# A change to a kernel

A Trainium2 kernel in raw Bass. Each change is traced through the code before it is run; then its result is given, and at the end why.

## The inputs

From the reference program:

~~~python
kernel_name = 'mk_gnn_preln_d2_gnn_r8_a77a34'
~~~

The reference program's inputs, by name, type and shape:

~~~text
x: float32 [12500, 64]
src: int32 [412500]
dst: int32 [412500]
edge_attr_16: float32 [412500, 16]
L0_gnn_W: float32 [64, 64]
L0_gnn_b: float32 [64]
L1_gnn_W_l: float32 [64, 64]
L1_gnn_b_l: float32 [64]
L1_gnn_W_r: float32 [64, 64]
L1_gnn_b_r: float32 [64]
L1_gnn_W_e: float32 [16, 64]
L1_gnn_att: float32 [4, 16]
L1_gnn_bias: float32 [64]
L1_gnn_gamma: float32 [64]
L1_gnn_beta: float32 [64]
~~~

## The kernel

This version passes the check below. Parts that the changes do not touch are left out, as marked.

~~~python
import concourse.bass as bass
from concourse import mybir
from contextlib import ExitStack
F32 = mybir.dt.float32
BF16 = mybir.dt.bfloat16
I32 = mybir.dt.int32
I16 = mybir.dt.int16
ALU = mybir.AluOpType
ACT = mybir.ActivationFunctionType
AX = mybir.AxisListType
ENG = mybir.EngineType
N = 12500
E = 412500
C = 64
H = 4
HC = C // H
ED = 16
T = 128
GT = 8
SLOTS = 4
GE = GT * T
BODIES = -(-E // (SLOTS * GE))
GROUPS = BODIES * SLOTS
BLK = -(-(GROUPS * GT) // T)
TILES = BLK * T
NP, NJ = 125, 100
JC = 4
CHUNKS = NJ // JC
NW = N + T
CD = C + H
BIG = 1.0e38
SLOPE = 0.2
LN_EPS = 1e-5
BN_EPS = 1e-5
DEN_EPS = 1e-16
PARTS = 5
JP = NJ // PARTS
JE = 10
ENDS = NJ // JE
REAL = -(-E // T)
FG = 2 * SLOTS
K = 29
DW = 6
PIECES = [range(k, min(k + 5, K)) for k in range(0, K, 5)]
HI = -(-N // T)
FAST = -(-REAL // (FG * GT + K))
DENSE0 = FAST * FG * GT
DENSE = FAST * K
assert DENSE0 + DENSE <= TILES
def gnn_kernel(nc, x, src_cols, dst_rows, dst_cols, first_dst, last_dst, edge_rows, w0, b0, w_l, b_l, w_r, b_r, w_e,
               att, bias, gamma, beta, out):
    ctx = ExitStack()
    with ctx:
        def sb(name, shape, dt=F32):
            return ctx.enter_context(nc.sbuf_tensor(name, shape, dt))
        def pb(name, shape, dt=F32):
            return ctx.enter_context(nc.psum_tensor(name, shape, dt))
        def sem(name):
            return ctx.enter_context(nc.semaphore(name))
        def dram(name, shape, dt=F32):
            return nc.dram_tensor(name, shape, dt, kind="Internal").ap()
# ... lines 62 to 70 left out
        acc0 = arena[0:C, :]
# ... lines 72 to 74 left out
        cont = sb("cont", [CD, TILES], BF16)
        single_prev = sb("single_prev", [CD, TILES], BF16)
        wide = sb("wide", [CD, TILES], BF16)
        by_tiles = sb("by_tiles", [C + 1, TILES], BF16)
        place_row = by_tiles[GT * H:GT * H + 1, :].bitcast(I16)
# ... lines 80 to 83 left out
        RING = SLOTS * GT * C + 2 * GE + HI * 3 * C // 2
        assert RING >= sum(sizes.values())
        ring = sb("ring", [T, RING])
        offs, at = {}, 0
        for key, size in sizes.items():
            offs[key] = at
            at += size
        def piece(key):
            return ring[:, offs[key]:offs[key] + sizes[key]]
        gbuf = piece("g").rearrange("p (s t c) -> p s t c", s=SLOTS, t=GT)
# ... lines 94 to 112 left out
        before = sb("before", [H, GT])
        beforex = sb("beforex", [H, GT * H])
        keep = sb("keep", [CD, 2, 2, GT])
# ... lines 116 to 120 left out
        counts = hs_all[:, 0:T * HI // 2].bitcast(BF16)
        counts_w = hs_all[:, 0:T * HI // 2]
        lo_hot = hs_all[:, T * HI // 2:T * HI // 2 + T].bitcast(BF16).rearrange("p (b l) -> p b l", b=2)
        key_hot = small[:, :].bitcast(BF16).rearrange("p (b k) -> p b k", b=2)
# ... lines 125 to 134 left out
        zero1 = sb("zero1", [T, 1])
# ... lines 136 to 167 left out
        mean = sb("mean", [NP, NJ])
        rstd = sb("rstd", [NP, NJ])
        stat = sb("stat", [NP, 3, C])
        pa = sb("pa", [T, BLK])
        jb = sb("jb", [T, BLK])
        ps_g = pb("ps_g", [T, 2, GT * C])
        ps_s = pb("ps_s", [T, 2, GE])
        ps_x = pb("ps_x", [T, 2, 512])
        ps_e = ps_x[:, 0, :]
        built_to = [ps_x[:, :, 0:DW * HI // 2], ps_g[:, :, 0:DW * HI // 2]]
        dense_ps = ps_g[:, 0, 0:3 * C].rearrange("p (k c) -> p k c", k=3)
        dense_t = ps_g[:, 1, 0:T]
        rows_to = ps_g[:, 0, :]
        ext_ps = ps_g[:, 1, 0:GT * H]
        resc_ps = ps_g[0:CD, 1, T:T + GT]
        lt_ps = ps_e[0:GT * H, 0:T]
        tails_ps = ps_e[0:H, 2 * T:2 * T + GT]
        hist_ps = ps_e[0:GT * H, 3 * T:3 * T + 1]
        def blocks(ap):
            return ap.rearrange("p (b e) -> p b e", e=T)
# ... lines 188 to 210 left out
        def acc_to(c):
            return ps_s[0:NP, c % 2, GE // 2:GE // 2 + JC * C]
# ... lines 213 to 231 left out
        dstf_set, loc_set, start_set, flags_set = sem("dstf_set"), sem("loc_set"), sem("start_set"), sem("flags_set")
# ... lines 233 to 241 left out
        slot_free = sem("slot_free")
        oh_set = [sem("oh_set0"), sem("oh_set1")]
        summed = [sem("summed0"), sem("summed1")]
        lastsum_set, prior_set, joined_set, firsts_sb, firsts_set, acc_set = (
            [sem(f"{n}{k}") for k in range(2)] for n in
            ("lastsum_set", "prior_set", "joined_set", "firsts_sb", "firsts_set", "acc_set"))
        keep_set, drop_set = [sem("keep_set0"), sem("keep_set1")], [sem("drop_set0"), sem("drop_set1")]
        xsum_set, stage_in, split_a, split_v, acc_zero = (
            sem("xsum_set"), sem("stage_in"), sem("split_a"), sem("split_v"), sem("acc_zero"))
        src_in, low_set, keys_set, hot_set, built, zeroed, added = (
            sem("src_in"), sem("low_set"), sem("keys_set"), sem("hot_set"), sem("built"), sem("zeroed"), sem("added"))
        dense_made, part_set, half_set, dsum_set, dsum_t, dense_set = (
            sem("dense_made"), sem("part_set"), sem("half_set"), sem("dsum_set"), sem("dsum_t"), sem("dense_set"))
        gather_done, dense_done, ones_row = sem("gather_done"), sem("dense_done"), sem("ones_row")
        acc_t, x1_set, cent1_set, sq1_set = sem("acc_t"), sem("x1_set"), sem("cent1_set"), sem("sq1_set")
        h1_t, h1t_set, lr_ps, parts_set, rest_set, xl_kept, xr_kept = (
            sem("h1_t"), sem("h1t_set"), sem("lr_ps"), sem("parts_set"), sem("rest_set"), sem("xl_kept"), sem("xr_kept"))
        lr_out = [sem("lr_out0"), sem("lr_out1")]
        xrw_in = [sem(f"xrw_in{s}") for s in range(SLOTS)]
        edge_in = [sem(f"edge_in{s}") for s in range(SLOTS)]
# ... lines 262 to 272 left out
        N_CONST = 14
        N_W = 10 + GT
        COUNTS = -(-(NJ + 1) // GT)
        def wait(eng, s, value):
            if not isinstance(value, int) or value > 0:
                eng.wait_ge(s, value)
        def each_body(eng, body):
            body(0)
            with eng.Fori(1, BODIES - 1) as i:
                body(i)
            body(BODIES - 1)
        def behind(i, s, lag):
            g = i * SLOTS + s - lag
            if isinstance(i, int) and not 0 <= g < GROUPS:
                return None
            return g, (s - lag) % SLOTS, i + (s - lag) // SLOTS
        def chunks_of(q):
            return range(q * JP // JC, (q + 1) * JP // JC) if 0 <= q < PARTS else ()
        def in_registers(engine, row, start, count, largest):
            return nc.values_load_multi_w_load_instructions(
                row[0:1, bass.ds(start, count)], engines=[engine], min_val=0, max_val=largest,
                skip_runtime_bounds_check_because="dst holds node numbers, and the flag bounds the rest")[1]
        def tile_bases(engine, g):
            return in_registers(engine, base_row, g * GT, GT, N)
        def either(eng, engine, fast, general):
            eng.wait_ge(flags_set, 1)
            allowed = nc.values_load_multi_w_load_instructions(
                flag_i[0:1, 0:1], engines=[engine], min_val=0, max_val=1,
                skip_runtime_bounds_check_because="the flag is 0 or 1")[1][0]
            with eng.If(allowed == 1):
                fast()
            with eng.Else():
                general()
        def fast_bodies(eng, body):
            body(0)
            with eng.Fori(1, FAST - 1) as i:
                body(i)
            body(FAST - 1)
        def before_group(i, s):
            return None if isinstance(i, int) and i * FG + s == 0 else i * FG + s - 1
        def rounds(i, s):
            return i * (FG // SLOTS) + s // SLOTS + 1
        block = ctx.enter_context(nc.Block())
        @block.sync
        def _(sp):
# ... lines 318 to 322 left out
            def layer0(i):
                for s in range(SLOTS):
                    wait(sp, gathered[0][s], i * (16 * GT))
                    sp.dma_start(idx[:, s, :], src_cols[:, bass.ds((i * SLOTS + s) * GT, GT)]).then_inc(idx_in[0][s], 16)
            layer0(0)
            for q in range(PARTS):
# ... lines 329 to 335 left out
            sp.wait_ge(xsum_set, 1)
            sp.dma_start(stage[:, 0:HI - 1, :], agg_table[0:(HI - 1) * T, :].rearrange("(h l) c -> l h c", l=T)).then_inc(stage_in, 16)
            sp.dma_start(stage[0:N - (HI - 1) * T, HI - 1, :], agg_table[(HI - 1) * T:N, :]).then_inc(stage_in, 16)
            def fast0(i):
                for s in range(SLOTS if isinstance(i, int) and i == 0 else 0, FG):
                    wait(sp, gathered[0][s % SLOTS], (rounds(i, s) - 1) * (16 * GT))
                    sp.dma_start(idx[:, s % SLOTS, :], src_cols[:, bass.ds((i * FG + s) * GT, GT)]).then_inc(idx_in[0][s % SLOTS], 16)
                    if s == SLOTS:
                        wait(sp, keys_set, i)
                        sp.dma_start(src_d[:], src_cols[:, bass.ds(DENSE0 + i * K, K)]).then_inc(src_in, 16)
            def general0():
                with sp.Fori(1, BODIES - 1) as i:
                    layer0(i)
                layer0(BODIES - 1)
# ... lines 350 to 408 left out
            def gather(layer, n, s, rnd, table, ready, used):
                wait(pool, used, n - SLOTS + 1)
                pool.wait_ge(idx_in[layer][s], 16 * rnd)
                pool.wait_ge(*ready)
                pool.sem_inc(slot_free, 1)
                for t in range(GT):
                    g.indirect_dma_start(out=gbuf[:, s, t, :], out_offset=None, in_=table,
                                         in_offset=bass.IndirectOffsetOnAxis(ap=idx[:, s, t:t + 1], axis=0)
                                         ).then_inc(gathered[layer][s], 16)
            def gather0(n, s, rnd):
                gather(0, n, s, rnd, agg_table, (table_out, 16 * PARTS), summed[0])
# ... lines 420 to 428 left out
        def _(dve):
            v = nc.vector
            steps = [0]
            def link(ins):
                steps[0] += 1
                ins.then_inc(v_step, 1)
                dve.wait_ge(v_step, steps[0])
# ... lines 436 to 471 left out
            def count(k):
                n = min(GT, NJ + 1 - k * GT)
                at = slice(k * GT, k * GT + n)
                dve.wait_ge(found_in[k % 2], sum(16 * min(GT, NJ + 1 - r * GT) for r in range(k % 2, k + 1, 2)))
                wait(dve, counted, k)
                link(v.tensor_tensor(less[:, 0:n, :], found[:, k % 2, 0:n, :],
                                     node_f[:, at].unsqueeze(2).to_broadcast([NP, n, T]), ALU.is_lt))
                v.tensor_reduce(below[:, at], less[:, 0:n, :], AX.X, ALU.add).then_inc(counted, 1)
# ... lines 480 to 504 left out
            v.tensor_tensor(blocks(loc_b), blocks(dst_f), base.unsqueeze(2).to_broadcast([T, BLK, T]),
                            ALU.subtract).then_inc(loc_set, 1)
            v.memset(blocks(start_b)[:, :, 0:1], 0.0)
            link(v.tensor_tensor(blocks(start_b)[:, :, 1:T], blocks(dst_f)[:, :, 1:T], blocks(dst_f)[:, :, 0:T - 1],
# ... lines 509 to 536 left out
            link(v.tensor_scalar(equal_all[0:H, :], equal_all[0:H, :], 2 * BIG, -BIG, ALU.mult, ALU.add))
            v.tensor_tensor(chain, cont[0:H, :], equal_all[0:H, :], ALU.min).then_inc(flags_set, 1)
            for k in range(9, COUNTS):
                count(k)
            dve.wait_ge(counted, COUNTS)
            link(v.scalar_tensor_tensor(below[:], rowblk[:], float(T), below[:], ALU.mult, ALU.add))
            v.tensor_tensor(dinv[:], below[:, 1:NJ + 1], below[:, 0:NJ], ALU.subtract).then_inc(deg_set, 1)
            dve.wait_ge(root_set, 1)
            link(v.reciprocal(dinv[:], dinv[:]))
# ... lines 546 to 553 left out
            link(v.tensor_tensor(xs3, xs3, hs3, ALU.add))
            v.memset(stage[:, HI - 1, :], 0.0).then_inc(xsum_set, 1)
            dve.wait_ge(flags_set, 1)
            dve.wait_ge(loc_out, 16)
            dve.wait_ge(start_out, 16 * H)
            def onehot(layer, g, b):
                wait(dve, summed[layer], g - 1)
                v.tensor_tensor(oh[:, b, :, 0:T - 1], loc[:, bass.ds(g * GT, GT)].unsqueeze(2).to_broadcast([T, GT, T - 1]),
                                iota_b[:, 0:T - 1].unsqueeze(1).to_broadcast([T, GT, T - 1]), ALU.is_equal)
                v.tensor_copy(oh[:, b, :, T - 1], lastm[:, bass.ds(g * GT, GT)]).then_inc(oh_set[layer], 1)
            def windows(b, rows):
                return ps_s[0:rows, b, :].rearrange("p (t n) -> p t n", n=T)
            def carry_lasts(layer, w, b, rows):
                dve.wait_ge(summed[layer], w + 1)
                v.tensor_copy(lastsum[0:rows, b, 1:GT + 1], windows(b, rows)[:, :, T - 1])
                v.tensor_copy(lastsum[0:rows, b, 0:1], lastsum[0:rows, 1 - b, GT:GT + 1]).then_inc(lastsum_set[layer], 1)
            def carry_wide(layer, w, b, rows):
                dve.wait_ge(lastsum_set[layer], w + 1)
                v.tensor_tensor(windows(b, rows)[:, :, T - 1], windows(b, rows)[:, :, T - 1], wide[0:rows, bass.ds(w * GT, GT)],
                                ALU.mult).then_inc(firsts_set[layer], 1)
            def carry_drop(layer, w, b, rows):
                dve.wait_ge(drop_set[layer], w + 1)
                dve.wait_ge(lastsum_set[layer], w + 1)
                v.tensor_tensor(joined[0:rows, :], keep[0:rows, b, 1, :], lastsum[0:rows, b, 0:GT],
                                ALU.mult).then_inc(prior_set[layer], 1)
            def carry_own(layer, w, b, rows):
                dve.wait_ge(prior_set[layer], w + 1)
                v.tensor_tensor(joined[0:rows, :], joined[0:rows, :], windows(b, rows)[:, :, 0], ALU.add).then_inc(joined_set[layer], 1)
            def carry_scan(layer, w, b, rows):
                dve.wait_ge(joined_set[layer], w + 1)
                wait(dve, firsts_sb[layer], w)
                v.tensor_tensor_scan(firsts[0:rows, b, :], keep[0:rows, b, 0, :], joined[0:rows, :],
                                     firsts[0:rows, 1 - b, GT - 1:GT], ALU.mult, ALU.add).then_inc(firsts_sb[layer], 1)
            def carry_firsts(layer, w, b, rows):
                dve.wait_ge(firsts_sb[layer], w + 1)
                v.tensor_copy(windows(b, rows)[:, :, 0], firsts[0:rows, b, :]).then_inc(firsts_set[layer], 1)
            def carry0(w, b):
                at = bass.ds(w * GT, GT)
                v.scalar_tensor_tensor(keep[0:C, b, 0, :], cont[0:C, at], 0.0, single_prev[0:C, at],
                                       ALU.is_gt, ALU.mult).then_inc(keep_set[0], 1)
                carry_lasts(0, w, b, C)
                dve.wait_ge(keep_set[0], w + 1)
                v.scalar_tensor_tensor(keep[0:C, b, 1, :], cont[0:C, at], 0.0, keep[0:C, b, 0, :],
                                       ALU.is_gt, ALU.subtract).then_inc(drop_set[0], 1)
                carry_wide(0, w, b, C)
                carry_drop(0, w, b, C)
                carry_own(0, w, b, C)
                carry_scan(0, w, b, C)
                carry_firsts(0, w, b, C)
            def split_table():
                for h in range(2):
                    at = slice(h * HI // 2, (h + 1) * HI // 2)
                    dve.wait_ge(split_a, h + 1)
                    v.tensor_tensor(stage[:, at], stage[:, at], table3[:, at, 0, :], ALU.subtract).then_inc(split_v, 1)
                for h in range(2):
                    at = slice(h * HI // 2, (h + 1) * HI // 2)
                    dve.wait_ge(split_a, h + 3)
                    dve.wait_ge(split_v, h + 1)
                    v.tensor_tensor(table3[:, at, 2, :], stage[:, at], table3[:, at, 1, :], ALU.subtract).then_inc(split_v, 1)
            def keys(i):
                dve.wait_ge(src_in, 16 * (i + 1))
                v.tensor_scalar(lo_i[:], src_d[:], T - 1, None, ALU.bitwise_and).then_inc(low_set, 1)
                v.tensor_scalar(hi_i[:], src_d[:], T.bit_length() - 1, None, ALU.arith_shift_right).then_inc(low_set, 1)
                dve.wait_ge(low_set, 2 * i + 2)
                v.tensor_copy(lo_f[:], lo_i[:])
                v.scalar_tensor_tensor(key_f[:], loc[:, bass.ds(DENSE0 + i * K, K)], float(HI), hi_i[:],
                                       ALU.mult, ALU.add).then_inc(keys_set, 1)
                dve.wait_ge(keys_set, i + 1)
            def hot(i, k):
                wait(dve, built, i * K + k - (1 if k > 0 else 0))
                v.tensor_scalar(lo_hot[:, k % 2, :], iota_b[:], lo_f[:, k:k + 1], None, ALU.is_equal)
                v.tensor_scalar(key_hot[:, k % 2, :], iota_k[:], key_f[:, k:k + 1], None, ALU.is_equal).then_inc(hot_set, 1)
            def add_counts(i, k, place):
                to = counts[:, bass.ds(place, DW * HI)].rearrange("p (h e) -> p h e", h=2)
                dve.wait_ge(zeroed, 2 * i + 2)
                dve.wait_ge(built, i * K + k + 1)
                wait(dve, added, i * K + k)
                v.tensor_tensor(to, to, built_to[k % 2], ALU.add).then_inc(added, 1)
            def dense_rows(i):
                dve.wait_ge(part_set, i + 1)
                v.tensor_tensor(part3, dense_ps[:, 1, :], part3, ALU.add).then_inc(half_set, 1)
                dve.wait_ge(half_set, i + 1)
                wait(dve, dsum_t, i)
                v.tensor_tensor(dsum[:, C:2 * C], dense_ps[:, 0, :], part3, ALU.add).then_inc(dsum_set, 1)
            def dense_add(i):
                first = in_registers(ENG.DVE, base_row, DENSE0 + i * K, 1, N)[0]
                to = acc0b[:, bass.ds(first, T)]
                dve.wait_ge(acc_zero, 1)
                wait(dve, dense_set, i)
                dve.wait_ge(dsum_t, i + 1)
                v.tensor_tensor(to, to, dense_t[C:2 * C, :], ALU.add).then_inc(dense_set, 1)
            def fast0(i):
                first, last = (isinstance(i, int) and i == at for at in (0, FAST - 1))
                for s in range(FG):
                    onehot(0, i * FG + s, s % 2)
                    w = before_group(i, s)
                    if w is not None:
                        carry0(w, (s - 1) % 2)
                    if s == 0:
                        if first:
                            split_table()
                            keys(0)
                        else:
                            dense_rows(i - 1)
                    if s < len(PIECES):
                        piece = PIECES[s]
                        places = in_registers(ENG.DVE, place_row, i * K + piece[0], len(piece), (T - DW) * HI)
                        for k in piece:
                            hot(i, k)
                            if k == 1 and not first:
                                dense_add(i - 1)
                            if k > piece[0]:
                                add_counts(i, k - 1, places[k - 1 - piece[0]])
                        add_counts(i, piece[-1], places[-1])
                    elif s == len(PIECES) and not last:
                        keys(i + 1)
            def fast_loop():
                fast_bodies(dve, fast0)
                carry0(FAST * FG - 1, 1)
                dense_rows(FAST - 1)
                dense_add(FAST - 1)
                dve.wait_ge(dense_set, FAST)
                dve.sem_inc(dense_done, 1)
            def layer0(i, s):
                n, w = behind(i, s, 0), behind(i, s, 1)
                if n is not None:
                    onehot(0, n[0], s % 2)
                if w is not None:
                    carry0(w[0], w[1] % 2)
            def general_loop():
                each_body(dve, lambda i: [layer0(i, s) for s in range(SLOTS)])
                layer0(BODIES, 0)
                dve.sem_inc(dense_done, 1)
            either(dve, ENG.DVE, fast_loop, general_loop)
            dve.wait_ge(gather_done, 1)
            v.memset(h_turn[C:C + 1], 1.0).then_inc(ones_row, 1)
            def add_sums(q):
                for c in chunks_of(q):
                    dve.wait_ge(acc_t, c + 1)
                    for k in range(JC):
                        j = c * JC + k
                        last = v.scalar_tensor_tensor(xs3[:, j, :], acc_to(c)[:, k * C:(k + 1) * C], dinv[:, j:j + 1],
                                                      xs3[:, j, :], ALU.mult, ALU.add)
                    last.then_inc(x1_set, 1)
            def centre(q):
                at = slice(q * JP, (q + 1) * JP)
                dve.wait_ge(x1_set, (q + 1) * JP // JC)
                link(v.tensor_reduce(mean[:, at], xs3[:, at, :], AX.X, ALU.add))
                link(v.tensor_scalar(mean[:, at], mean[:, at], 1.0 / C, None, ALU.mult))
                v.tensor_tensor(hs3[:, at, :], xs3[:, at, :], mean[:, at].unsqueeze(2).to_broadcast([NP, JP, C]),
                                ALU.subtract).then_inc(cent1_set, 1)
            def variance(q):
                at = slice(q * JP, (q + 1) * JP)
                dve.wait_ge(sq1_set, q + 1)
                link(v.tensor_reduce(rstd[:, at], squares1[:, q % 2], AX.X, ALU.add))
                v.tensor_scalar(rstd[:, at], rstd[:, at], 1.0 / C, None, ALU.mult).then_inc(var_set, 1)
            def normed(q):
                at = slice(q * JP, (q + 1) * JP)
                dve.wait_ge(std_set, q + 2)
                link(v.reciprocal(rstd[:, at], rstd[:, at]))
                dve.wait_ge(cent1_set, q + 1)
                v.scalar_tensor_tensor(hs3[:, at, :], hs3[:, at, :], 0.0, rstd[:, at].unsqueeze(2).to_broadcast([NP, JP, C]),
                                       ALU.max, ALU.mult).then_inc(h_set, 1)
            def split_xr(c):
                b = c % 2
                xr_ps = ps_g[0:NP, b, :].rearrange("p (j k) -> p j k", j=JC)[:, :, C:2 * C]
                dve.wait_ge(parts_set, 3 * c + 2)
                v.tensor_tensor(xr_rest[:, b], xr_ps, xr_parts[:, b, :, 0, :], ALU.subtract).then_inc(rest_set, 1)
                dve.wait_ge(parts_set, 3 * c + 3)
                dve.wait_ge(rest_set, c + 1)
                v.tensor_tensor(xr_parts[:, b, :, 2, :], xr_rest[:, b], xr_parts[:, b, :, 1, :],
                                ALU.subtract).then_inc(xr_kept, 1)
            for q in range(PARTS + 2):
                if q < PARTS:
# ... lines 728 to 736 left out
            def one_hot_t(n, s, rnd):
                dve.wait_ge(edge_in[s], 48 * (rnd + 1))
                wait(dve, g_made, n - 1)
                v.tensor_scalar(oht[:, s % 2, :], locr[:, s, :], part_f[:, 0:1], None, ALU.is_equal).then_inc(oht_set, 1)
# ... lines 741 to 743 left out
            def layer1(i, s):
# ... lines 745 to 764 left out
                if z is not None:
                    at = bass.ds(z * GT, GT)
                    dve.wait_ge(ext_made, 2 * z + 2)
                    wait(dve, summed[1], z - 1)
                    v.tensor_tensor(keep[:, zb, 0, :], resc_ps, single_prev[:, at], ALU.mult).then_inc(keep_set[1], 1)
                    w8 = ext_ps.rearrange("p (t h) -> p t h", t=GT)
                    v.tensor_copy(msg[:, zb, :, C:CD], w8)
                    dve.wait_ge(keep_set[1], z + 1)
                    v.tensor_tensor(keep[:, zb, 1, :], resc_ps, keep[:, zb, 0, :], ALU.subtract).then_inc(drop_set[1], 1)
                    v.tensor_tensor(msg[:, zb, :, 0:C].rearrange("p t (h c) -> p t h c", h=H),
                                    gbuf[:, zs].rearrange("p t (h c) -> p t h c", h=H),
# ... lines 776 to 821 left out
                if y is not None:
                    dve.wait_ge(segmax_set, y + 1)
                    v.tensor_tensor(diff[:, T:T + 1], hist[:], segmax[:, 0:1], ALU.subtract)
                    v.tensor_tensor(diff[:, 0:T], lt_ps, segmax[:], ALU.subtract).then_inc(diff_set, 1)
                if n is not None:
                    dve.wait_ge(prod_set, n + 1)
# ... lines 828 to 831 left out
            def num(c):
                return ps_s[0:NP, c % 2, :].rearrange("p (k e) -> p k e", k=2)[:, :, 0:JE // 2 * CD].rearrange(
                    "p k (j d) -> p k j d", d=CD)
            def rden_of(c):
                return rden[:, c % 2].rearrange("p (k j) h -> p k j h", k=2)
# ... lines 837 to 855 left out
            def sum_squares(q):
                dve.wait_ge(sq_set, q + 1)
                v.tensor_reduce(sq_sum[:, q, :], sq[:, q % 2, :].rearrange("p (j c) -> p c j", c=C), AX.X,
                                ALU.add).then_inc(sqsum_set, 1)
            for q in range(PARTS):
                at = slice(q * JP, (q + 1) * JP)
                v.tensor_tensor(y3[:, at, :], y3[:, at, :], stat[:, 0, :].unsqueeze(1).to_broadcast([NP, JP, C]),
                                ALU.subtract).then_inc(cent_set, 1)
                if q > 0:
                    sum_squares(q - 1)
            sum_squares(PARTS - 1)
            dve.wait_ge(sqsum_ps, 1)
            v.tensor_scalar(stat[:, 2, :], ps_g[0:NP, 1, 0:C], 1.0 / N, None, ALU.mult).then_inc(var_set, 1)
            dve.wait_ge(std_set, PARTS + 2)
            link(v.reciprocal(stat[:, 2, :], stat[:, 2, :]))
            link(v.tensor_tensor(stat[:, 2, :], stat[:, 2, :], gam_s[:], ALU.mult))
            def finish(q):
                at = slice(q * JP, (q + 1) * JP)
                dve.wait_ge(gelu_set, q + 1)
                v.tensor_tensor(hs3[:, at, :], y3[:, at, :], xs3[:, at, :], ALU.add).then_inc(y_done, 1)
# ... lines 876 to 883 left out
        def _(act):
# ... lines 885 to 890 left out
            for to, vec in ((b0_s, b0), (bias_s, bias), (gam_s, gamma), (bet_s, beta)):
                act.dma_start(to[:], vec.partition_broadcast(NP)).then_inc(w_in, 16)
            act.dma_start(att_s[:], att.rearrange("h c -> (h c)").partition_broadcast(T)).then_inc(w_in, 16)
            act.wait_ge(consts_set, N_CONST)
# ... lines 895 to 899 left out
            for c in range(CHUNKS):
                act.wait_ge(h_t, c + 1)
                wait(act, lin_ps, c - 1)
                a.activation(h_turn[0:C, c % 2].rearrange("p k q -> p (k q)"), ps_s[0:C, c % 2, 0:JC * NP],
                             ACT.Copy).then_inc(ht_set, 1)
                if c > 0:
                    act.wait_ge(lin_ps, c)
                    a.activation(hs[:, (c - 1) * JC * C:c * JC * C], ps_g[0:NP, (c - 1) % 2, 0:JC * C], ACT.Copy).then_inc(lin_kept, 1)
            act.wait_ge(lin_ps, CHUNKS)
            a.activation(hs[:, (CHUNKS - 1) * JC * C:], ps_g[0:NP, (CHUNKS - 1) % 2, 0:JC * C], ACT.Copy).then_inc(lin_kept, 1)
            act.wait_ge(deg_set, 1)
            a.activation(dinv[:], dinv[:], ACT.Sqrt, bias=ones[0:NP, 0:1]).then_inc(root_set, 1)
            def keep_sums(layer, w, b, rows, acc):
                bases = tile_bases(ENG.Activation, w)
                act.wait_ge(firsts_set[layer], 2 * w + 2)
                for t in range(GT):
                    wait(act, acc_set[layer], w * GT + t)
                    act.wait_ge(flags_set, 1)
                    a.activation(acc[:, bass.ds(bases[t], T)], ps_s[0:rows, b, t * T:(t + 1) * T],
                                 ACT.Copy).then_inc(acc_set[layer], 1)
            act.wait_ge(flags_set, 1)
            a.activation(arena[:, :], zero1[:, 0:1].to_broadcast([T, NW]), ACT.Copy).then_inc(acc_zero, 1)
            act.wait_ge(acc_zero, 1)
            def split_table():
                act.wait_ge(stage_in, 32)
                act.wait_ge(loc_out, 16)
                act.wait_ge(start_out, 16 * H)
                for k in range(2):
                    for h in range(2):
                        at = slice(h * HI // 2, (h + 1) * HI // 2)
                        wait(act, split_v, h + 1 if k == 1 else 0)
                        a.activation(table3[:, at, k, :], stage[:, at], ACT.Copy).then_inc(split_a, 1)
            def clear(h):
                half = slice(h * T * HI // 4, (h + 1) * T * HI // 4)
                a.activation(counts_w[:, half], zero1[:, 0:1].to_broadcast([T, T * HI // 4]), ACT.Copy).then_inc(zeroed, 1)
            def dense_part(i):
                act.wait_ge(dense_made, i + 1)
                wait(act, dsum_t, i)
                a.activation(part3, dense_ps[:, 2, :], ACT.Copy).then_inc(part_set, 1)
            def fast0(i):
                first = isinstance(i, int) and i == 0
                for s in range(FG):
                    if s == 0:
                        if first:
                            split_table()
                            act.wait_ge(split_v, 4)
                        else:
                            dense_part(i - 1)
                        clear(0)
                    w = before_group(i, s)
                    if w is not None:
                        keep_sums(0, w, (s - 1) % 2, C, acc0)
                    if s == 0:
                        clear(1)
            def fast_loop():
                fast_bodies(act, fast0)
                keep_sums(0, FAST * FG - 1, 1, C, acc0)
                dense_part(FAST - 1)
                act.wait_ge(acc_set[0], FAST * FG * GT)
                act.sem_inc(gather_done, 1)
            def layer0(i, s):
                w = behind(i, s, 1)
                if w is not None:
                    keep_sums(0, w[0], w[1] % 2, C, acc0)
            def general_loop():
                each_body(act, lambda i: [layer0(i, s) for s in range(SLOTS)])
                layer0(BODIES, 0)
                act.wait_ge(acc_set[0], GROUPS * GT)
                act.sem_inc(gather_done, 1)
            either(act, ENG.Activation, fast_loop, general_loop)
            def square(q):
                act.wait_ge(cent1_set, q + 1)
                wait(act, var_set, q)
                a.activation(squares1[:, q % 2].rearrange("p j c -> p (j c)"), hs[:, q * JP * C:(q + 1) * JP * C],
                             ACT.Square).then_inc(sq1_set, 1)
            def root(q):
                at = slice(q * JP, (q + 1) * JP)
                act.wait_ge(var_set, q + 2)
                a.activation(rstd[:, at], rstd[:, at], ACT.Sqrt, bias=eps_ln[:, 0:1]).then_inc(std_set, 1)
            def turned(c):
                act.wait_ge(h1_t, c + 1)
                wait(act, lr_ps, c - 1)
                a.activation(h_turn[0:C, c % 2].rearrange("p k q -> p (k q)"), ps_s[0:C, c % 2, 0:JC * NP],
                             ACT.Copy).then_inc(h1t_set, 1)
            def split(c):
                b = c % 2
                rows = ps_g[0:NP, b, :].rearrange("p (j k) -> p j k", j=JC)
                act.wait_ge(lr_ps, c + 1)
                wait(act, lr_out[b], 32 * (c // 2))
                a.activation(lr_keep[:, b], rows[:, :, 0:C], ACT.Copy).then_inc(xl_kept, 1)
                a.activation(xr_parts[:, b, :, 0, :], rows[:, :, C:2 * C], ACT.Copy).then_inc(parts_set, 2)
                act.wait_ge(rest_set, c + 1)
                a.activation(xr_parts[:, b, :, 1, :], xr_rest[:, b], ACT.Copy).then_inc(parts_set, 1)
            for q in range(PARTS + 2):
                if q < PARTS:
# ... lines 995 to 1002 left out
            def layer1(i, s):
                y, w = behind(i, s, 1), behind(i, s, 3)
                if w is not None:
                    keep_sums(1, w[0], w[1] % 2, CD, acc1)
                if y is not None:
                    y = y[0]
                    act.wait_ge(diff_set, y + 1)
                    wait(act, ext_made, 2 * y)
                    a.activation(expt[:], diff[:], ACT.Exp).then_inc(exp_set, 1)
# ... lines 1012 to 1025 left out
        def _(pe):
# ... lines 1027 to 1029 left out
            for k in range(BLK):
                m.matmul(ps_g[0:NP, 0, 0:NJ + 1], in_b[:, k, :], jlt[:, k, :], start=(k == 0), stop=False)
                last = m.matmul(ps_g[0:NP, 0, 0:NJ + 1], ge_b[:, k, 0:NP], ones_b[:, 0:NJ + 1], start=False, stop=(k == BLK - 1))
            last.then_inc(rows_ps, 1)
            def turn_rows(c, to):
                for k in range(JC):
                    last = m.transpose(ps_s[0:C, c % 2, k * NP:(k + 1) * NP], hs3[:, c * JC + k, :], ident[0:NP, 0:NP])
                last.then_inc(to, 1)
            pe.wait_ge(rows_set, 1)
            pe.wait_ge(h_set, 1)
            for c in range(CHUNKS + 1):
# ... lines 1041 to 1043 left out
                if c > 0:
# ... lines 1045 to 1047 left out
                    for k in range(JC):
                        last = m.matmul(ps_g[0:NP, d % 2, k * C:(k + 1) * C], h_turn[0:C, d % 2, k, :], w0_s[:], start=True, stop=True)
                    last.then_inc(lin_ps, 1)
            def sums(layer, g, b, rows, rows_of):
                pe.wait_ge(oh_set[layer], g + 1)
                wait(pe, acc_set[layer], (g - 1) * GT)
                for t in range(GT):
                    last = m.matmul(ps_s[0:rows, b, t * T:(t + 1) * T], rows_of(t), oh[:, b, t, :], start=True, stop=True)
                last.then_inc(summed[layer], 1)
            def layer0(i, s):
                pe.wait_ge(gathered[0][s], 16 * GT * (i + 1))
                sums(0, i * SLOTS + s, s % 2, C, lambda t: gbuf[:, s, t, :])
            def build(i, k):
                pe.wait_ge(hot_set, i * K + k + 1)
                wait(pe, added, i * K + k - (1 if k > 0 else 0))
                if k == 1:
                    wait(pe, dense_set, i)
                for h in range(2):
                    last = m.matmul(built_to[k % 2][:, h, :], lo_hot[:, k % 2, :],
                                    key_hot[:, k % 2, h * DW * HI // 2:(h + 1) * DW * HI // 2], start=True, stop=True)
                last.then_inc(built, 1)
            def dense(i, part):
                by_hi = counts.rearrange("p (d h) -> p h d", h=HI)
                pe.wait_ge(added, i * K + K)
                for h in range(part * HI // 2, (part + 1) * HI // 2):
                    last = m.matmul(dense_ps.rearrange("p k c -> p (k c)"), by_hi[:, h, :], table3[:, h].rearrange("p k c -> p (k c)"),
                                    start=(h == 0), stop=(h == HI - 1))
                if part == 1:
                    last.then_inc(dense_made, 1)
            def dense_turn(i):
                pe.wait_ge(consts_f, 1)
                pe.wait_ge(dsum_set, i + 1)
                m.transpose(dense_t, dsum[:], ident[:]).then_inc(dsum_t, 1)
            def fast0(i):
                first = isinstance(i, int) and i == 0
                for s in range(FG):
                    pe.wait_ge(gathered[0][s % SLOTS], 16 * GT * rounds(i, s))
                    sums(0, i * FG + s, s % 2, C, lambda t: gbuf[:, s % SLOTS, t, :])
                    if s == 0 and not first:
                        dense_turn(i - 1)
                    if s < len(PIECES):
                        for k in PIECES[s]:
                            build(i, k)
                    else:
                        dense(i, s - len(PIECES))
            def fast_loop():
                fast_bodies(pe, fast0)
                dense_turn(FAST - 1)
            either(pe, ENG.PE, fast_loop, lambda: each_body(pe, lambda i: [layer0(i, s) for s in range(SLOTS)]))
            pe.wait_ge(gather_done, 1)
            pe.wait_ge(dense_done, 1)
            def product(d):
                pe.wait_ge(h1t_set, d + 1)
                wait(pe, xl_kept, d - 1)
                wait(pe, xr_kept, d - 1)
                for k in range(JC):
                    last = m.matmul(ps_g[0:NP, d % 2, k * 2 * C:(k + 1) * 2 * C], h_turn[:, d % 2, k, :], wlr[:], start=True, stop=True)
                last.then_inc(lr_ps, 1)
            pe.wait_ge(ones_row, 1)
            for q in range(PARTS + 2):
                for c in chunks_of(q):
                    wait(pe, x1_set, c - 1)
                    for k in range(JC):
                        last = m.matmul(acc_to(c)[:, k * C:(k + 1) * C], acc0_n[:, c * JC + k, :], ident2[:], start=True, stop=True)
                    last.then_inc(acc_t, 1)
                for c in chunks_of(q - 2):
                    pe.wait_ge(h_set, q)
# ... lines 1115 to 1121 left out
            def layer1(i, s):
# ... lines 1123 to 1129 left out
                if z is not None:
# ... lines 1131 to 1136 left out
                    pe.wait_ge(resc_set, z + 1)
                    m.matmul(resc_ps, by_chan[:], resc[:], start=True, stop=True).then_inc(ext_made, 1)
                if n is not None:
                    n = n[0]
# ... lines 1141 to 1144 left out
                if y is not None:
                    pe.wait_ge(consts_f, 1)
                    pe.wait_ge(tails_set, y + 1)
                    m.matmul(tails_ps, by_head[:], tails[:], start=True, stop=True).then_inc(tails_made, 1)
                if n is not None:
                    pe.wait_ge(consts_f, 1)
                    pe.wait_ge(oht_set, n + 1)
                    pe.wait_ge(xrw_in[s], 16 * GT * (i + 1))
                    for t in range(GT):
                        for k in range(3):
                            last = m.matmul(rows_to[:, t * C:(t + 1) * C], oht[:, s % 2, t * T:(t + 1) * T], xrw[:, s, t, k, :],
                                            start=False, stop=(t == GT - 1 and k == 2))
                    last.then_inc(g_made, 1)
                if y is not None:
                    pe.wait_ge(consts_f, 1)
                    pe.wait_ge(beforex_set, y + 1)
                    m.matmul(hist_ps, beforex[:], ones[0:H, 0:1], start=True, stop=True).then_inc(hist_made, 1)
                if z is not None:
                    pe.wait_ge(msg_set, z + 1)
# ... lines 1164 to 1168 left out
            for c in range(ENDS + 1):
                if c < ENDS:
                    wait(pe, y_set, c - 1)
                    for k in range(JE):
                        at = k // (JE // 2) * (GE // 2) + k % (JE // 2) * CD
                        last = m.transpose(ps_s[0:NP, c % 2, at:at + CD], acc1_n[:, c * JE + k, :], ident[0:CD, 0:CD])
                    last.then_inc(num_t, 1)
                if c > 0:
                    pe.wait_ge(y_set, c)
# ... lines 1178 to 1181 left out
            for q in range(PARTS):
                last = m.matmul(ps_g[0:NP, 1, 0:C], ones[0:NP, 0:NP], sq_sum[:, q, :], start=(q == 0), stop=(q == PARTS - 1))
            last.then_inc(sqsum_ps, 1)
_INS = ["x", "src_cols", "dst_rows", "dst_cols", "first_dst", "last_dst", "edge_rows", "L0_gnn_W", "L0_gnn_b", "L1_gnn_W_l",
        "L1_gnn_b_l", "L1_gnn_W_r", "L1_gnn_b_r", "L1_gnn_W_e", "L1_gnn_att", "L1_gnn_bias", "L1_gnn_gamma", "L1_gnn_beta"]
def lay_out(inputs):
    import numpy as _np
    def tiles(a, pad):
        padded = _np.full((TILES * T,) + a.shape[1:], pad, a.dtype)
        padded[:E] = a
        return padded.reshape((TILES, T) + a.shape[1:])
# ... lines 1193 to 1200 left out
def kernel(**inputs):
# ... lines 1202 to 1207 left out
    for name in _INS:
        a = laid[name]
        arrays[f"in_{name}_dram"] = a
        args.append(nc.dram_tensor(f"in_{name}_dram", a.shape, _mybir.dt.from_np(a.dtype), kind="ExternalInput").ap())
    args.append(nc.dram_tensor("out_dram", (N, C), F32, kind="ExternalOutput").ap())
# ... lines 1213 to 1216 left out
~~~

## The check

Each version is built for the chip and then run in the instruction-level simulator with its race detector on. The run must end, and the outputs must be finite and agree with the reference within bounds. A version can fail by a data race, a semaphore race, a deadlock, NaN or inf, wrong values, a read of memory that it has not written, or a refusal by the build. The simulator fills memory that was never written with NaN and refuses most reads of bytes that still belong to an earlier tile.

## Change 1, to the kernel above

~~~diff
--- before.py
+++ after.py
@@ -174,7 +174,7 @@
         ps_s = pb("ps_s", [T, 2, GE])
         ps_x = pb("ps_x", [T, 2, 512])
         ps_e = ps_x[:, 0, :]
-        built_to = [ps_x[:, :, 0:DW * HI // 2], ps_g[:, :, 0:DW * HI // 2]]
+        built_to = [ps_x, ps_g]
         dense_ps = ps_g[:, 0, 0:3 * C].rearrange("p (k c) -> p k c", k=3)
         dense_t = ps_g[:, 1, 0:T]
         rows_to = ps_g[:, 0, :]
@@ -248,8 +248,8 @@
         keep_set, drop_set = [sem("keep_set0"), sem("keep_set1")], [sem("drop_set0"), sem("drop_set1")]
         xsum_set, stage_in, split_a, split_v, acc_zero = (
             sem("xsum_set"), sem("stage_in"), sem("split_a"), sem("split_v"), sem("acc_zero"))
-        src_in, low_set, keys_set, hot_set, built, zeroed, added = (
-            sem("src_in"), sem("low_set"), sem("keys_set"), sem("hot_set"), sem("built"), sem("zeroed"), sem("added"))
+        src_in, low_set, keys_set, hot_set, built, zeroed, added, kept = (
+            sem("src_in"), sem("low_set"), sem("keys_set"), sem("hot_set"), sem("built"), sem("zeroed"), sem("added"), sem("kept"))
         dense_made, part_set, half_set, dsum_set, dsum_t, dense_set = (
             sem("dense_made"), sem("part_set"), sem("half_set"), sem("dsum_set"), sem("dsum_t"), sem("dense_set"))
         gather_done, dense_done, ones_row = sem("gather_done"), sem("dense_done"), sem("ones_row")
@@ -589,17 +589,18 @@
                 v.tensor_copy(windows(b, rows)[:, :, 0], firsts[0:rows, b, :]).then_inc(firsts_set[layer], 1)
             def carry0(w, b):
                 at = bass.ds(w * GT, GT)
-                v.scalar_tensor_tensor(keep[0:C, b, 0, :], cont[0:C, at], 0.0, single_prev[0:C, at],
-                                       ALU.is_gt, ALU.mult).then_inc(keep_set[0], 1)
-                carry_lasts(0, w, b, C)
-                dve.wait_ge(keep_set[0], w + 1)
-                v.scalar_tensor_tensor(keep[0:C, b, 1, :], cont[0:C, at], 0.0, keep[0:C, b, 0, :],
-                                       ALU.is_gt, ALU.subtract).then_inc(drop_set[0], 1)
-                carry_wide(0, w, b, C)
-                carry_drop(0, w, b, C)
-                carry_own(0, w, b, C)
-                carry_scan(0, w, b, C)
-                carry_firsts(0, w, b, C)
+                def step1():
+                    v.scalar_tensor_tensor(keep[0:C, b, 0, :], cont[0:C, at], 0.0, single_prev[0:C, at],
+                                           ALU.is_gt, ALU.mult).then_inc(keep_set[0], 1)
+                    carry_lasts(0, w, b, C)
+                    dve.wait_ge(keep_set[0], w + 1)
+                    v.scalar_tensor_tensor(keep[0:C, b, 1, :], cont[0:C, at], 0.0, keep[0:C, b, 0, :],
+                                           ALU.is_gt, ALU.subtract).then_inc(drop_set[0], 1)
+                def step2():
+                    carry_wide(0, w, b, C)
+                    carry_drop(0, w, b, C)
+                return [step1, step2, lambda: carry_own(0, w, b, C), lambda: carry_scan(0, w, b, C),
+                        lambda: carry_firsts(0, w, b, C)]
             def split_table():
                 for h in range(2):
                     at = slice(h * HI // 2, (h + 1) * HI // 2)
@@ -623,12 +624,14 @@
                 wait(dve, built, i * K + k - (1 if k > 0 else 0))
                 v.tensor_scalar(lo_hot[:, k % 2, :], iota_b[:], lo_f[:, k:k + 1], None, ALU.is_equal)
                 v.tensor_scalar(key_hot[:, k % 2, :], iota_k[:], key_f[:, k:k + 1], None, ALU.is_equal).then_inc(hot_set, 1)
-            def add_counts(i, k, place):
-                to = counts[:, bass.ds(place, DW * HI)].rearrange("p (h e) -> p h e", h=2)
-                dve.wait_ge(zeroed, 2 * i + 2)
+            def add_first(i, k, place):
+                to = counts[:, bass.ds(place, HI)]
+                if k == 0:
+                    dve.wait_ge(zeroed, i + 1)
                 dve.wait_ge(built, i * K + k + 1)
+                wait(dve, kept, i * K + k)
                 wait(dve, added, i * K + k)
-                v.tensor_tensor(to, to, built_to[k % 2], ALU.add).then_inc(added, 1)
+                v.tensor_tensor(to, to, built_to[k % 2][:, 0, 0:HI], ALU.add).then_inc(added, 1)
             def dense_rows(i):
                 dve.wait_ge(part_set, i + 1)
                 v.tensor_tensor(part3, dense_ps[:, 1, :], part3, ALU.add).then_inc(half_set, 1)
@@ -647,29 +650,32 @@
                 for s in range(FG):
                     onehot(0, i * FG + s, s % 2)
                     w = before_group(i, s)
-                    if w is not None:
-                        carry0(w, (s - 1) % 2)
+                    steps = carry0(w, (s - 1) % 2) if w is not None else [lambda: None] * 5
                     if s == 0:
                         if first:
                             split_table()
                             keys(0)
                         else:
                             dense_rows(i - 1)
-                    if s < len(PIECES):
-                        piece = PIECES[s]
+                    piece = PIECES[s] if s < len(PIECES) else ()
+                    if piece:
                         places = in_registers(ENG.DVE, place_row, i * K + piece[0], len(piece), (T - DW) * HI)
-                        for k in piece:
-                            hot(i, k)
-                            if k == 1 and not first:
-                                dense_add(i - 1)
-                            if k > piece[0]:
-                                add_counts(i, k - 1, places[k - 1 - piece[0]])
-                        add_counts(i, piece[-1], places[-1])
+                    for r, step in enumerate(steps):
+                        step()
+                        if r < len(piece):
+                            hot(i, piece[r])
+                            if r > 0:
+                                if piece[r] == 1 and not first:
+                                    dense_add(i - 1)
+                                add_first(i, piece[r - 1], places[r - 1])
+                    if piece:
+                        add_first(i, piece[-1], places[-1])
                     elif s == len(PIECES) and not last:
                         keys(i + 1)
             def fast_loop():
                 fast_bodies(dve, fast0)
-                carry0(FAST * FG - 1, 1)
+                for step in carry0(FAST * FG - 1, 1):
+                    step()
                 dense_rows(FAST - 1)
                 dense_add(FAST - 1)
                 dve.wait_ge(dense_set, FAST)
@@ -679,7 +685,8 @@
                 if n is not None:
                     onehot(0, n[0], s % 2)
                 if w is not None:
-                    carry0(w[0], w[1] % 2)
+                    for step in carry0(w[0], w[1] % 2):
+                        step()
             def general_loop():
                 each_body(dve, lambda i: [layer0(i, s) for s in range(SLOTS)])
                 layer0(BODIES, 0)
@@ -909,10 +916,11 @@
             a.activation(hs[:, (CHUNKS - 1) * JC * C:], ps_g[0:NP, (CHUNKS - 1) % 2, 0:JC * C], ACT.Copy).then_inc(lin_kept, 1)
             act.wait_ge(deg_set, 1)
             a.activation(dinv[:], dinv[:], ACT.Sqrt, bias=ones[0:NP, 0:1]).then_inc(root_set, 1)
-            def keep_sums(layer, w, b, rows, acc):
-                bases = tile_bases(ENG.Activation, w)
+            def keep_sums(layer, w, b, rows, acc, tiles=range(GT), bases=None):
+                if bases is None:
+                    bases = tile_bases(ENG.Activation, w)
                 act.wait_ge(firsts_set[layer], 2 * w + 2)
-                for t in range(GT):
+                for t in tiles:
                     wait(act, acc_set[layer], w * GT + t)
                     act.wait_ge(flags_set, 1)
                     a.activation(acc[:, bass.ds(bases[t], T)], ps_s[0:rows, b, t * T:(t + 1) * T],
@@ -929,9 +937,16 @@
                         at = slice(h * HI // 2, (h + 1) * HI // 2)
                         wait(act, split_v, h + 1 if k == 1 else 0)
                         a.activation(table3[:, at, k, :], stage[:, at], ACT.Copy).then_inc(split_a, 1)
-            def clear(h):
-                half = slice(h * T * HI // 4, (h + 1) * T * HI // 4)
-                a.activation(counts_w[:, half], zero1[:, 0:1].to_broadcast([T, T * HI // 4]), ACT.Copy).then_inc(zeroed, 1)
+            def clear():
+                a.activation(counts_w, zero1[:, 0:1].to_broadcast([T, T * HI // 2]), ACT.Copy).then_inc(zeroed, 1)
+            def keep_counts(i, k, place):
+                if k == 0:
+                    act.wait_ge(zeroed, i + 1)
+                wait(act, kept, i * K + k)
+                act.wait_ge(built, i * K + k + 1)
+                act.wait_ge(flags_set, 1)
+                a.activation(counts[:, bass.ds(place + HI, (DW - 1) * HI)], built_to[k % 2][:, 1, 0:(DW - 1) * HI],
+                             ACT.Copy).then_inc(kept, 1)
             def dense_part(i):
                 act.wait_ge(dense_made, i + 1)
                 wait(act, dsum_t, i)
@@ -945,12 +960,18 @@
                             act.wait_ge(split_v, 4)
                         else:
                             dense_part(i - 1)
-                        clear(0)
+                        clear()
                     w = before_group(i, s)
+                    piece = PIECES[s] if s < len(PIECES) else ()
+                    if piece:
+                        places = in_registers(ENG.Activation, place_row, i * K + piece[0], len(piece), (T - DW) * HI)
                     if w is not None:
-                        keep_sums(0, w, (s - 1) % 2, C, acc0)
-                    if s == 0:
-                        clear(1)
+                        bases = tile_bases(ENG.Activation, w)
+                    for r in range(5):
+                        if r < len(piece):
+                            keep_counts(i, piece[r], places[r])
+                        if w is not None and r in (2, 3):
+                            keep_sums(0, w, (s - 1) % 2, C, acc0, range((r - 2) * GT // 2, (r - 1) * GT // 2), bases)
             def fast_loop():
                 fast_bodies(act, fast0)
                 keep_sums(0, FAST * FG - 1, 1, C, acc0)
@@ -1059,21 +1080,21 @@
                 sums(0, i * SLOTS + s, s % 2, C, lambda t: gbuf[:, s, t, :])
             def build(i, k):
                 pe.wait_ge(hot_set, i * K + k + 1)
-                wait(pe, added, i * K + k - (1 if k > 0 else 0))
+                for s in (added, kept):
+                    wait(pe, s, i * K + k - (1 if k > 0 else 0))
                 if k == 1:
                     wait(pe, dense_set, i)
-                for h in range(2):
-                    last = m.matmul(built_to[k % 2][:, h, :], lo_hot[:, k % 2, :],
-                                    key_hot[:, k % 2, h * DW * HI // 2:(h + 1) * DW * HI // 2], start=True, stop=True)
-                last.then_inc(built, 1)
-            def dense(i, part):
+                m.matmul(built_to[k % 2][:, 0, 0:HI], lo_hot[:, k % 2, :], key_hot[:, k % 2, 0:HI], start=True, stop=True)
+                m.matmul(built_to[k % 2][:, 1, 0:(DW - 1) * HI], lo_hot[:, k % 2, :], key_hot[:, k % 2, HI:DW * HI],
+                         start=True, stop=True).then_inc(built, 1)
+            def dense(i):
                 by_hi = counts.rearrange("p (d h) -> p h d", h=HI)
                 pe.wait_ge(added, i * K + K)
-                for h in range(part * HI // 2, (part + 1) * HI // 2):
+                pe.wait_ge(kept, i * K + K)
+                for h in range(HI):
                     last = m.matmul(dense_ps.rearrange("p k c -> p (k c)"), by_hi[:, h, :], table3[:, h].rearrange("p k c -> p (k c)"),
                                     start=(h == 0), stop=(h == HI - 1))
-                if part == 1:
-                    last.then_inc(dense_made, 1)
+                last.then_inc(dense_made, 1)
             def dense_turn(i):
                 pe.wait_ge(consts_f, 1)
                 pe.wait_ge(dsum_set, i + 1)
@@ -1088,8 +1109,8 @@
                     if s < len(PIECES):
                         for k in PIECES[s]:
                             build(i, k)
-                    else:
-                        dense(i, s - len(PIECES))
+                    elif s == len(PIECES):
+                        dense(i)
             def fast_loop():
                 fast_bodies(pe, fast0)
                 dense_turn(FAST - 1)
~~~

### Trace

1. Hunks in order.
- `built_to` becomes whole `ps_x` and `ps_g`, each [128, 2, 512] fp32, two banks.
- Semaphore `kept` is new.
- `carry0` returns five steps instead of issuing at once.
- `add_counts` becomes `add_first`: DVE adds only the first HI columns, from bank 0.
- DVE `fast0` interleaves steps, `hot` and `add_first`; `dense_rows` now precedes the carry.
- The fast tail and `layer0` run the steps.
- `keep_sums` takes `tiles` and `bases`.
- `clear` becomes one write with one `zeroed` increment. `keep_counts` on ACT copies the other (DW-1)*HI columns from bank 1.
- ACT `fast0` interleaves `keep_counts` with half `keep_sums`.
- PE `build` waits on both `added` and `kept` and splits columns HI and 5*HI. `dense` runs whole at s == 6.

2. Sizes. HI = ceil(12500/128) = 98. The matmuls write 98 and 5*98 = 490 columns, each at most 512, each in its own 2 KiB bank (GT*C = 512 too). `key_hot` is sliced 0:98 and 98:588. The largest place is 122*98 = 11956; `place + HI` plus 490 ends at 12544 = T*HI, the exact width of `counts`. ACT reads fp32 PSUM and writes bf16 SBUF. DVE has one PSUM input. Both are legal, and counts up to 128 are exact in bf16.

3. Does a copy instead of an add lose counts? Tile k's window starts at its base node. `key_f` is loc*HI+hi and tiles follow sorted dst, so tile k's last node is at most tile k+1's base. Tile k+1's first block is added; the nodes after its base got nothing but zeros from tile k. Overwriting zeros is right, if places do not decrease within a body. Fill tiles: REAL = 3223, FAST = ceil(3223/93) = 35, DENSE0 = 2240; body 33 covers tiles 3197..3225, of which three are padding, and body 34 is all padding. Their place comes from code left out, partly in `lay_out`. A padding node number at N would keep it rising; the printed bound `N` on bases agrees. This stays a residual risk.

4. Do DVE and ACT meet in `counts`? `add_first(k)` touches [p_k, p_k+98); `keep_counts(j)` writes [p_j+98, p_j+588). For j >= k these are disjoint since p_j >= p_k. For j < k they can overlap, and `wait(dve, kept, i * K + k)` says copies 0..k-1 are done. The opposite direction, ACT copy k over an earlier add j < k: the add ends at p_j+98 <= p_k+98. Disjoint. ACT against its own earlier copy is closed by `wait(act, kept, i * K + k)`; DVE against its own by the `added` wait.

5. Clearing. ACT in body i >= 1 runs `dense_part(i - 1)`, which waits `dense_made` >= i, incremented by the last matmul of `dense`, and matmuls complete in program order. `dense` had waited `added` and `kept` at i*K+K. So clearing all of `counts_w` follows all readers and writers. DVE at k = 0 waits `zeroed` i+1, and ACT the same; values are 1, 2, ..., 35, one per body. For k > 0 DVE has already passed that wait. In body 0 `stage_in` follows `xsum_set`, after the last shown reads of `hs3`.

6. PSUM reuse. `build(k)` waits both semaphores at iK+k-1, so tiles up to k-2 are drained from both banks of that tensor. For k = 0 both waits cover the whole previous body. During draining DVE reads bank 0 and ACT bank 1, which the Trainium skill's PSUM page allows at once; PE meanwhile writes the other tensor. `dense_ps` is `ps_g` bank 0: ACT reads it, then `part_set`, then DVE. `dense_t` is `ps_g` bank 1: PE writes it after `dsum_set`, and the last odd tile, k = 27, was drained by the `kept` wait in `dense`. Its reader `dense_add(i - 1)` ends in `dense_set`, which `build(i, 1)` awaits before writing `ps_g`. Closed.

7. Does the interleave deadlock? Take a middle slot s with pieces p0..p4, w = g-1. DVE: step1 needs `summed` w+1, done by PE one slot earlier. hot(p0); step2, hot(p1), add(p0); step3, hot(p2), add(p1); step4, hot(p3), add(p2); step5 gives `firsts_set` 2w+2. ACT runs counts p0, p1, p2, and only then waits on `firsts_set`. add(p2) needs built p2 and kept p0, p1: all precede ACT's block. hot(p3) needs built through p1. build(p2) needs added and kept through p0. So step5 is reached. Afterwards ACT stores tiles 0..3, copies p3, stores 4..7, copies p4. add(p3) needs kept through p2, and add(p4) needs kept through p3, which waits only for the first half of `keep_sums`. build(p4) needs both through p2. PE `sums(g + 1)` wants `acc_set` g*GT, given when ACT ends the slot. No cycle.

8. Edges. Piece 5 has four tiles, 25..28: at r = 4 DVE only runs step5, then `add_first` of 28; ACT's r = 4 does nothing. At r = 3 ACT needs built 28, whose hot comes at DVE r = 3, before step5. Slots 6 and 7 have empty pieces; steps alone run, and s = 6 reaches `keys(i + 1)`. At s = 0 of a later body `dense_rows` blocks DVE until `part_set`; ACT needs `dense_made`, issued by PE at s = 6, and `keep_sums` for slot 7, whose `firsts_set` DVE has already given. PE `dense_turn` follows `sums`, whose one-hot DVE wrote first. `dense_add(i - 1)` comes at r = 1, before add(0). In body 0 the steps are empty lambdas and w is None, so only counts are handled.

9. One-hot buffers: hot(k) waits built iK+k-1, so matmuls of k-2 have read that half. `lo_f` is rewritten at s = 6 after add(28) saw built 28. `ps_s`: both halves of `keep_sums` wait `firsts_set` 2w+2, and DVE's steps for w+1 use the other b. `acc_set` still climbs by one through t = 0..7, so semaphore waits keep their meaning.

10. Names. The local `steps` in `fast0` does not disturb `link`, which closes over the outer list. The loop variable `s` in `build` is local. ACT's new read of `place_row` comes after `flags_set` in `either` and after `loc_out` and `start_out` in `split_table`; the writer of that row is left out. ACT holds 13 loaded values, up from 8; the Trainium skill does not say how many registers there are. One added semaphore is small.

11. Weighing. The riskiest new access is ACT's overwriting copy into `counts` beside DVE's add. It is closed by `wait(dve, kept, i * K + k)` and by rising places. Remaining doubts are the place of padding tiles and the unseen writer of `place_row`. The forecast is a pass.

Verdict before the run: it passes the check (chance of passing: 85 in 100).

### Result

The version passed the check.

## Why change 1 passed

A near version deadlocked:

~~~text
DeadlockException: Deadlock detected!
simulate(): machine quiescent with 9 timeline(s) still parked — deadlock:
  Core 0: ACT waits for DVE, DVE waits for ACT.
  The program has branches, so an instruction said to be still to come may never run.
  Core 0: ACT is stuck at I-7139 (EventSemaphore, just before kernel.py:926): firsts_set0 (Sem161) is 1 and must be >= 2. DVE I-3346 (TensorCopy, kernel.py:589) would add 1, but comes 3 instructions after I-3339, where DVE is stuck; 70 more instructions would add to it.
[cut]
~~~

From that version to this one:

~~~diff
--- before.py
+++ after.py
@@ -968,9 +968,9 @@
                     if w is not None:
                         bases = tile_bases(ENG.Activation, w)
-                    for r in range(GT // 2 + 1):
+                    for r in range(5):
                         if r < len(piece):
                             keep_counts(i, piece[r], places[r])
-                        if w is not None and r < GT // 2:
-                            keep_sums(0, w, (s - 1) % 2, C, acc0, range(2 * r, 2 * r + 2), bases)
+                        if w is not None and r in (2, 3):
+                            keep_sums(0, w, (s - 1) % 2, C, acc0, range((r - 2) * GT // 2, (r - 1) * GT // 2), bases)
             def fast_loop():
                 fast_bodies(act, fast0)
~~~

The change could most easily have broken in the order of ACT's work inside a slot. `firsts_set` reaches 2w+2 only at DVE's fifth step, `carry_firsts`. Before that, at r = 3, DVE runs `add_first` for the third tile, whose `wait(dve, kept, i * K + k)` needs ACT's first two copies. The line `if w is not None and r in (2, 3):` puts three `keep_counts` ahead of the first `keep_sums`, so DVE reaches `carry_firsts`. The fourth add comes after that step, so its wait for the third copy closes no cycle.

The near version called `keep_sums` already at r = 0, after one copy. In body 0, slot 1, w is 0 and the tiles are 5 to 9. ACT copies tile 5, making `kept` 6, then waits for `firsts_set` 2. The message shows that wait, with the value at 1 from `carry_wide`. DVE adds tiles 5 and 6, then needs `kept` at 7 for tile 7. The message names no semaphore for DVE's stop, so this is the likely one; it fits the TensorCopy of `carry_firsts` standing 3 instructions later.

The rule comes from the code: each engine runs its own stream in order, so a wait must not precede an increment that the other engine needs first. The overwriting copy is ordered by the same `kept` wait and relies on places that do not decrease.

On a chip. No chip run of this version is shown, and a pass in the simulator leaves that open.

The trace in hindsight. The forecast was right. Step 7 decided it: "ACT runs counts p0, p1, p2, and only then waits on `firsts_set`", together with the third add needing copies of p0 and p1.

Step 8 is false in "In body 0 the steps are empty lambdas and w is None". `before_group` returns None only when `i * FG + s == 0`, so only slot 0 of body 0 is empty. Slots 1 to 7 carry groups 0 to 6, and slot 1 is where the near version stopped.

Steps 3 and 10 rested on left-out lines for the padding tiles' places and the writer of `place_row`. The result settles both for the tested input in the simulator, and the build accepted the 13 values that step 10 counted. Other inputs: not run.

To carry over. When work of two engines is interleaved in rounds, list for each engine's blocking wait which increments the other engine needs before it can give that value, and check that they all stand ahead of the wait, starting with the first slot that has both kinds of work.
